# A change to a kernel

A Trainium2 kernel in raw Bass. Each change is traced through the code before it is run; then its result is given, and at the end why.

## The inputs

From the reference program:

~~~python
kernel_name = 'mk_flamingo_gated_d2_seqx_r4_af06a6'
~~~

The reference program's inputs, by name, type and shape:

~~~text
x: float32 [2, 1024, 256]
ctx_2048: float32 [2, 77, 512]
mask_BxS2_if0: int32 [2, 77]
g_xattn: float32 [2]
g_ffn: float32 [2]
L0_xattn_W_in: float32 [256, 256]
L0_xattn_b_in: float32 [256]
L0_xattn_g_res: float32 [256]
L0_xattn_g_init: float32 [512]
L0_ffn_Wr: float32 [256, 8]
L0_ffn_br: float32 [8]
L0_ffn_W1: float32 [8, 256, 1024]
L0_ffn_b1: float32 [8, 1024]
L0_ffn_W2: float32 [8, 1024, 256]
L0_ffn_b2: float32 [8, 256]
L1_xattn_w_qkv: float32 [768, 256]
L1_xattn_w_proj: float32 [256, 256]
L1_xattn_b_proj: float32 [256]
L1_ffn_gate_w: float32 [32, 256]
L1_ffn_w1: float32 [32, 256, 192]
L1_ffn_w3: float32 [32, 256, 192]
L1_ffn_w2: float32 [32, 192, 256]
L1_ffn_e_bias: float32 [32]
~~~

## The kernel

This version passes the check below. Parts that the changes do not touch are left out, as marked.

~~~python
from contextlib import ExitStack, contextmanager
import numpy as np
import concourse.bass as bass
from concourse import mybir
F32 = mybir.dt.float32
BF16 = mybir.dt.bfloat16
U32 = mybir.dt.uint32
I32 = mybir.dt.int32
ALU = mybir.AluOpType
ACT = mybir.ActivationFunctionType
AX = mybir.AxisListType
P = 128
B, S, D = 2, 1024, 256
DK = D // P
NTOK = B * S
NTILE = NTOK // P
TPB = S // P
CL, CD = 77, 512
# ... lines 19 to 21 left out
E1, K1, I1 = 32, 4, 192
# ... lines 23 to 26 left out
HEADS, HD = 16, D // 16
# ... lines 28 to 30 left out
MT = 1 + TPB
# ... lines 32 to 45 left out
EARLY = 26
ATT0 = EARLY * W13_BYTES
class Memory:
    pass
class Chain:
    def __init__(self, eng, sem, carrier=None):
        self.eng, self.sem, self.base, self.k, self.it, self.per, self.carrier = eng, sem, 0, 0, None, 0, carrier
    def __call__(self, ins):
        self.k += 1
        ins.then_inc(self.sem, 1)
        at = self.base + self.k
        self.eng.wait_ge(self.sem, at if self.it is None else self.it * self.per + at)
        if self.carrier is not None:
            self.eng.sem_inc(self.carrier, 1)
    @contextmanager
    def turns(self, it, per, times):
        self.base, self.k, self.it, self.per = self.base + self.k, 0, it, per
        yield
        assert self.k == per, (self.k, per)
        self.base, self.k, self.it = self.base + per * times, 0, None
def tile_loop(eng, n, ring, body):
    for j in range(ring + 1):
        body(j, j % ring, j // ring, j == 0, False)
    turns = (n - 2 - ring) // ring
    with eng.Fori(1, 1 + turns) as t:
        for u in range(ring):
# ... lines 72 to 77 stand in the diff
    v.tensor_tensor(tmp[1], stats[:, :, 1], stats[:, :, 4], ALU.subtract)
    ch(v.tensor_tensor(tmp[2], stats[:, :, 2], stats[:, :, 5], ALU.add))
    v.tensor_scalar(mean, tmp[0], 0.5, None, ALU.mult)
    ch(v.tensor_tensor(tmp[3], tmp[1], tmp[1], ALU.mult))
    ch(v.tensor_scalar(tmp[2], tmp[2], 1.0 / n, None, ALU.mult))
    ch(v.scalar_tensor_tensor(var, tmp[3], 0.25, tmp[2], ALU.mult, ALU.add))
    ch(v.tensor_scalar(ve, var, eps, None, ALU.add))
def make_env(nc, ctx, a, out):
    e = Memory()
    e.nc, e.a, e.out = nc, a, out
    def sb(name, shape, dt=F32):
        return ctx.enter_context(nc.sbuf_tensor(name, shape, dt))
    e.used = []
    def new_semaphore(name):
        e.used.append(nc.alloc_semaphore(name=name))
        return e.used[-1]
    e.sem = new_semaphore
    e.w0_in, e.w13_in, e.w2_in = (ctx.enter_context(nc.semaphore(n)) for n in ("w0_in", "w13_in", "w2_in"))
    e.x = sb("x_resident", [P, NTILE, D])
    e.arena = sb("arena", [P, ARENA // 4])
    e.scr = sb("scratch", [P, NTILE * D])
    e.ident = sb("ident", [P, P])
    e.identb = sb("identb", [P, P], BF16)
    e.earlier = sb("earlier", [P, P], BF16)
    e.onesb = sb("onesb", [P, P], BF16)
    e.iota = sb("iota", [P, P])
    e.iota_p = sb("iota_p", [P, 1])
    e.steps = sb("steps", [P, NTILE])
    e.stats = sb("stats", [P, NTILE, 6])
    e.mean = sb("mean", [P, NTILE])
    e.rstd = sb("rstd", [P, NTILE])
# ... lines 109 to 112 left out
    e.tg = sb("tanh_gates", [P, 4])
    e.ebias = sb("ebias", [P, E1])
# ... lines 115 to 118 left out
    e.xg = sb("xg", [P, RING1, D])
    e.ysb = sb("ysb", [P, RING1, D])
    e.icol = sb("icol", [P, 4, K1], U32)
    e.ps = ctx.enter_context(nc.psum_tensor("ps", [P, 8, HB], F32))
    def dram(name, shape, dt=F32):
        return nc.dram_tensor(name, shape, dt, kind="Internal").ap()
    e.xn = [dram("xn0", [NTOK, D]), dram("xn1", [NTOK, D])]
# ... lines 126 to 128 left out
    def carve(off, shape, dt=F32, base=e.arena):
        n = int(np.prod(shape))
        words = n * (2 if dt == BF16 else 4) // 4
        v = base[:].rearrange("p a b -> p (a b)") if len(base.shape) == 3 else base[:]
        v = v[:, off // 4: off // 4 + words]
        if dt != F32:
            v = v.bitcast(dt)
        if len(shape) == 2:
            v = v.rearrange("p (a b) -> p a b", b=shape[1])
        if len(shape) == 3:
            v = v.rearrange("p (a b c) -> p a b c", b=shape[1], c=shape[2])
        if len(shape) == 4:
            v = v.rearrange("p (a b c d) -> p a b c d", b=shape[1], c=shape[2], d=shape[3])
        return v
    e.carve = carve
    e.w1 = carve(W1_0, [E0, DK, H0])
    e.w2 = carve(W2_0, [E0, HK0, D])
    e.w13 = carve(0, [E1, DK, 2 * I1])
# ... lines 147 to 150 left out
    e.ctx = carve(o, [B, CD])[0:CL]; o += B * CD * 4
    e.b1T = carve(o, [E0 * HK0]); o += E0 * HK0 * 4
    e.wr = carve(o, [DK, E0]); o += DK * E0 * 4
    e.br = carve(o, [E0]); o += E0 * 4
    e.free0 = o
    e.dep = carve(o, [B, D]); o += B * D * 4
    e.plug = carve(o, [NTOK], BF16); o += NTOK * 2
    e.winT = carve(o, [DK, D]); o += DK * D * 4
# ... lines 159 to 161 left out
    e.bproj = carve(o, [D]); o += D * 4
    e.gateT = carve(o, [DK, E1])
    return e
def prepare(e):
    nc, a, ps = e.nc, e.a, e.ps
    sem = e.sem
# ... lines 168 to 198 left out
    turn = []
# ... lines 200 to 212 left out
    with nc.Block() as block:
# ... lines 214 to 262 left out
        def _(pe):
            pe.wait_ge(consts, 1)
            pe.wait_ge(small_in, 16 * (N_SMALL - 1))
            for n, (src, rows, dst, scale) in enumerate(turn):
                if n >= 4:
                    pe.wait_ge(tr_done, n - 3)
                nc.tensor.transpose(ps[:, n % 4, 0:rows], src, e.ident[0:rows, 0:rows]).then_inc(tr_raw, 1)
            pe.wait_ge(lens_ready, 1)
            nc.tensor.matmul(ps[0:CL, 4, 0:B], tri[0:CL, :], lens[0:CL, :], start=True, stop=True).then_inc(bidx_raw, 1)
# ... lines 272 to 274 left out
            for b in range(B):
                pe.wait_ge(at_ready, b + 1)
                for h in range(S // HB):
                    if b == 0:
                        pe.wait_ge(tr_done, len(turn))
# ... lines 280 to 283 left out
        def _(act):
            act.wait_ge(small_in, 16 * (N_SMALL - 1))
            nc.scalar.activation(e.tg[:], g4, ACT.Tanh)
            for n, (src, rows, dst, scale) in enumerate(turn):
                act.wait_ge(tr_raw, n + 1)
                if scale is None:
                    nc.scalar.activation(dst, ps[:, n % 4, 0:rows], ACT.Copy).then_inc(tr_done, 1)
                else:
                    nc.scalar.activation(dst, ps[:, n % 4, 0:rows], ACT.Copy, scale=scale).then_inc(tr_done, 1)
            act.wait_ge(var_ready, 1)
            nc.scalar.activation(e.std[:], e.ve[:], ACT.Sqrt).then_inc(std_ready, 1)
            act.wait_ge(var_ready, 2)
            nc.scalar.activation(e.std[:], e.ve[:], ACT.Sqrt).then_inc(std_ready, 1)
            act.wait_ge(var_ready, 3)
            nc.scalar.activation(cm[0:CL, 6, :], cm[0:CL, 5, :], ACT.Sqrt).then_inc(std_ready, 1)
        @block.vector
        def _(dve):
# ... lines 301 to 313 left out
            v.tensor_scalar(e.ve[:], e.tmp[:, 1, :], RMS_EPS, None, ALU.add).then_inc(var_ready, 1)
# ... lines 315 to 323 left out
            v.tensor_tensor(c[5], c[0], c[6], ALU.add).then_inc(var_ready, 1)
            dve.wait_ge(std_ready, 3)
            ch(v.reciprocal(c[7], c[6]))
            for b in range(B):
                v.scalar_tensor_tensor(u[0:CL, b, :], e.ctx[:, b, 0:D], cm[0:CL, 7, b:b + 1], ginit[0:CL, :], ALU.mult, ALU.mult).then_inc(u_ready, 1)
            v.tensor_copy(lens[0:CL, :], lens_i[0:CL, :]).then_inc(lens_ready, 1)
            dve.wait_ge(bidx_raw, 1)
            ch(v.tensor_scalar(bidx[0:CL, :], ps[0:CL, 4, 0:B], -1.0, None, ALU.add))
            ch(v.tensor_scalar(wrap[0:CL, :], bidx[0:CL, :], 0.0, float(S), ALU.is_lt, ALU.mult))
            ch(v.tensor_tensor(bidx[0:CL, :], bidx[0:CL, :], wrap[0:CL, :], ALU.add))
            for b in range(B):
                dve.wait_ge(dep_raw, b + 1)
                ch(v.tensor_tensor(e.dep[0:CL, b, :], ps[0:CL, 5 + b, 0:D], bin_[0:CL, :], ALU.add))
            dve.wait_ge(consts, 1)
            for b in range(B):
                row = e.plug[0:CL, b * S:(b + 1) * S]
                v.tensor_scalar(at[0:CL, :], iota_t[0:CL, :], bidx[0:CL, b:b + 1], None, ALU.is_equal).then_inc(at_ready, 1)
# ... lines 341 to 343 left out
                count = ps[0:CL, 2:4, :].rearrange("p a b -> p (a b)")
                ch(v.tensor_tensor_scan(count, at[0:CL, :], at[0:CL, :], 0.0, ALU.add, ALU.max))
                ch(v.tensor_scalar(at[0:CL, :], count, -1.0, 0.0, ALU.add, ALU.max))
                ch(v.tensor_scalar(row, at[0:CL, :], float(CL - 1), None, ALU.min))
def depool_mixer(e):
# ... lines 349 to 399 stand in the diff
    wr = (e.wr, e.gateT)[layer]
    nm = f"rt{layer}_"
    xn_ready, xT_raw, xT_ready = sem(nm + "xn_ready"), sem(nm + "xT_raw"), sem(nm + "xT_ready")
    lg_raw, lg_done, step = sem(nm + "lg_raw"), sem(nm + "lg_done"), sem(nm + "step")
    var_ready, std_ready = sem(nm + "var"), sem(nm + "std")
    U = 4
    stored = [sem(nm + f"xn_stored{u}") for u in range(U)]
    xn = e.carve(0, [U, D], base=e.scr)
    xT = e.carve(U * D * 4, [U, DK, P], base=e.scr)
    e.logits = e.carve(2 * U * D * 4, [NTILE, ne], base=e.scr)
    TURNS = NTILE // U
    with nc.Block() as block:
        @block.vector
        def _(dve):
            v = nc.vector
            ch = Chain(dve, step)
            moments(ch, nc, e.stats, D, e.mean[:], e.var[:], e.ve[:], [e.tmp[:, n, :] for n in range(4)], LN_EPS)
            v.engine_nop().then_inc(var_ready, 1)
# ... lines 418 to 444 stand in the diff
            nc.scalar.activation(e.std[:], e.ve[:], ACT.Sqrt).then_inc(std_ready, 1)
            with act.Fori(0, TURNS) as t:
                for u in range(U):
                    act.wait_ge(xT_raw, t * U + u + 1)
                    nc.scalar.activation(xT[:, u, :, :].rearrange("p k t -> p (k t)"), ps[:, u, 0:D], ACT.Copy).then_inc(xT_ready, 1)
        @block.sync
        def _(sp):
            with sp.Fori(0, TURNS) as t:
                for u in range(U):
                    i = t * U + u
                    sp.wait_ge(xn_ready, i + 1)
                    sp.dma_start(e.xn[layer][bass.ds(i * P, P), :], xn[:, u, :]).then_inc(stored[u], 16)
            for u in range(U):
# ... lines 458 to 475 stand in the diff
    nm = f"ro{layer}_"
    step, act_in, act_out = sem(nm + "step"), sem(nm + "act_in"), sem(nm + "act_out")
    mask_ready, rank_raw, first_ready, first_raw = sem(nm + "mask"), sem(nm + "rank_raw"), sem(nm + "first"), sem(nm + "first_raw")
    pick_ready, pick_used, token_raw = sem(nm + "pick_ready"), sem(nm + "pick_used"), sem(nm + "token_raw")
    pool_step = sem(nm + "pool_step")
    if layer == 0:
        free = [[e.arena, e.free0, TOP]]
    else:
        done = 2 * 4 * D * 4
        ring = RING1 * D * 4
        free = [[e.scr, 0, done], [e.scr, done + NTILE * E1 * 4, NTILE * D * 4], [e.xg, 0, ring], [e.ysb, 0, ring]]
# ... lines 487 to 493 left out
    N = NTILE * ne
# ... lines 495 to 510 left out
    ex = buf([NTILE, K0]); tot = buf([NTILE])
# ... lines 512 to 514 left out
    with nc.Block() as block:
        if layer == 1:
            @block.sync
            def _(sp):
                for x in range(W2_TOP, E1):
                    load_w2(e, sp, x)
        @block.gpsimd
        def _(pool):
            nc.gpsimd.iota(token, pattern=[[P, NTILE], [0, kk]], base=0, channel_multiplier=1, allow_small_or_imprecise_dtypes=True).then_inc(pool_step, 1)
        @block.scalar
        def _(act):
            act.wait_ge(act_in, 1)
            if layer == 0:
                nc.scalar.activation(ex, ex, ACT.Exp).then_inc(act_out, 1)
            else:
                nc.scalar.activation(sig, e.logits, ACT.Exp, scale=-1.0).then_inc(act_out, 1)
        @block.vector
        def _(dve):
# ... lines 533 to 552 left out
            v.tensor_tensor(maskb, maskb if kk > 2 else chosen[:, 0], chosen[:, kk - 1], ALU.add).then_inc(mask_ready, 1)
            if layer == 0:
                v.tensor_tensor(ex, top[:, :, 0:kk], bc(top[:, :, 0], kk), ALU.subtract).then_inc(act_in, 1)
# ... lines 556 to 605 left out
        def _(pe):
            pe.wait_ge(mask_ready, 1)
            m = maskb.rearrange("p i e -> p (i e)")
            nc.tensor.matmul(ps[:, 0, 0:N], e.earlier[:], m, start=True, stop=True).then_inc(rank_raw, 1)
            nc.tensor.matmul(ps[:, 1, 0:N], e.onesb[:], m, start=True, stop=True).then_inc(rank_raw, 1)
            pe.wait_ge(first_ready, 1)
            nc.tensor.transpose(ps[0:1, 2, 0:P], first, e.ident[:]).then_inc(first_raw, 1)
            def pick(q, u, begin, end):
                pe.wait_ge(pick_ready, q + 1)
                ins = nc.tensor.matmul(ps[:, 3, 0:nt], row_is[:, u, :], col_is[:, u, :], start=begin, stop=end)
                ins.then_inc(token_raw if end else pick_used, 1)
            for u in range(W):
                pick(u, u, u == 0, False)
            with pe.Fori(1, NQ // W - 1) as t:
                for u in range(W):
                    pick(t * W + u, u, False, False)
            for q in range(NQ - W, NQ):
                pick(q, q % W, False, q == NQ - 1)
def gather_tiles(e, layer, block, gathered, x_turned):
# ... lines 625 to 628 left out
    def _(pool):
        icol = e.icol[:].rearrange("p a b -> p (a b)")
        def body(j, r, turn, first, last):
            if not (isinstance(j, int) and j < ring):
                pool.wait_ge(x_turned, j + (1 - ring))
            nc.gpsimd.tensor_copy(icol[:, r:r + 1], e.token_u[:, bass.ds(j, 1)]).then_inc(icol_ready, 1)
            pool.wait_ge(icol_ready, j + 1)
            pool.sem_inc(carrier, 1)
            pool.indirect_dma_start(out=e.xg[:, r, :], out_offset=None, in_=e.xn[layer],
                                    in_offset=bass.IndirectOffsetOnAxis(ap=icol[:, r:r + 1], axis=0)).then_inc(gathered[r], 16)
        for j in range(ring):
            body(j, j, 0, j == 0, False)
        turns = (nt - ring) // ring
        with pool.Fori(1, 1 + turns) as t:
            for u in range(ring):
                body(t * ring + u, u, t, False, False)
        for j in range(ring * (1 + turns), nt):
            body(j, j % ring, j // ring, False, False)
def experts0(e):
    nc, ps, sem = e.nc, e.ps, e.sem
    gathered = [sem(f"e0_gathered{r}") for r in range(RING0)]
    x_turned, xT_ready = sem("e0_x_turned"), sem("e0_xT_ready")
# ... lines 651 to 653 left out
    xT = e.carve(0, [DK, P], base=e.scr)
# ... lines 655 to 659 left out
    with nc.Block() as block:
        gather_tiles(e, 0, block, gathered, x_turned)
        @block.tensor
        def _(pe):
# ... lines 664 to 669 left out
            def down(j):
                ex = pe.value_load(e.expert[0:1, bass.ds(j, 1)], min_val=0, max_val=E0 - 1)
# ... lines 672 to 677 left out
            def body(j, r, turn, first, last):
                ex = pe.value_load(e.expert[0:1, bass.ds(j, 1)], min_val=0, max_val=E0 - 1)
# ... lines 680 to 697 left out
        def _(act):
            def copy_x(j):
                act.wait_ge(x_turned, j + 1)
                nc.scalar.activation(xT.rearrange("p k t -> p (k t)"), ps[:, XB, 0:D], ACT.Copy).then_inc(xT_ready, 1)
            def body(j, r, turn, first, last):
                for n in range(HH):
                    act.wait_ge(h_raw, j * HH + n + 1)
                    nc.scalar.activation(h[:, n * HB:(n + 1) * HB], ps[:, HB0 + n, :], ACT.Copy).then_inc(h_copied, 1)
                if not last:
                    copy_x(j + 1)
            copy_x(0)
            tile_loop(act, NT0, RING0, body)
        @block.vector
        def _(dve):
            v = nc.vector
            def out(j, r, turn, fresh):
                ex = dve.value_load(e.expert[0:1, bass.ds(j, 1)], min_val=0, max_val=E0 - 1)
                if not fresh:
                    dve.wait_ge(y_stored[r], turn * 16)
                dve.wait_ge(y_raw, j + 1)
                v.tensor_tensor(e.ysb[:, r, :], ps[:, YB, 0:D], e.b2bc[:, ex, :], ALU.add).then_inc(y_ready, 1)
            def body(j, r, turn, first, last):
                if not first:
                    out(j - 1, (r - 1) % RING0, turn if r else turn - 1, isinstance(j, int) and j <= RING0)
                ex = dve.value_load(e.expert[0:1, bass.ds(j, 1)], min_val=0, max_val=E0 - 1)
                for k in range(HK0):
                    if k % HALF == 0:
                        dve.wait_ge(h_turned, j * HH + k // HALF + 1)
                    v.tensor_scalar(hT[:, k, :], ps[:, TB + k // HALF, (k % HALF) * P:(k % HALF + 1) * P],
                                    e.b1T[:, bass.ds(ex * HK0 + k, 1)], 0.0, ALU.add, ALU.max).then_inc(hT_ready, 1)
# ... lines 728 to 730 left out
        def _(sp):
            def body(j, r, turn, first, last):
                sp.wait_ge(y_ready, j + 1)
                sp.dma_start(e.y[0][bass.ds(j * P, P), :], e.ysb[:, r, :]).then_inc(y_stored[r], 16)
            tile_loop(sp, NT0, RING0, body)
            for r in range(RING0):
                sp.wait_ge(y_stored[r], 16 * ((NT0 - 1 - r) // RING0 + 1))
def experts1(e):
    nc, ps, sem = e.nc, e.ps, e.sem
    gathered = [sem(f"e1_gathered{r}") for r in range(RING1)]
    x_turned, xT_ready = sem("e1_x_turned"), sem("e1_xT_ready")
    gu_raw, silu_ready, a_ready, a_turned, aT_ready = (sem("e1_" + n) for n in ("gu_raw", "silu_ready", "a_ready", "a_turned", "aT_ready"))
# ... lines 743 to 745 left out
    xT = e.carve(o, [2, DK, P], base=e.scr); o += 2 * DK * P * 4
# ... lines 747 to 754 left out
    with nc.Block() as block:
        gather_tiles(e, 1, block, gathered, x_turned)
        @block.tensor
        def _(pe):
            def turn_x(j, r, turn):
                pe.wait_ge(gathered[r], turn * 16 + 16)
# ... lines 761 to 763 left out
            def gate_up(j, r, ex):
                pe.wait_ge(xT_ready, j + 1)
# ... lines 766 to 773 left out
            def down(j, r):
                ex = expert(j)
                if at_least(j, 2):
                    pe.wait_ge(y_ready, j - 1)
                pe.wait_ge(aT_ready, j + 1)
                for k in range(2):
                    last = nc.tensor.matmul(ps[:, YB + r % 2, 0:D], aT[0:IH, r % 2, k, :], e.w2b[0:IH, ex, k, :], start=(k == 0), stop=(k == 1))
                last.then_inc(y_raw, 1)
            def expert(j):
                return pe.value_load(e.expert[0:1, bass.ds(j, 1)], min_val=0, max_val=E1 - 1)
            def body(j, r, turn, first, last):
# ... lines 785 to 787 left out
                if isinstance(j, int) and j == 2:
                    pe.wait_ge(e.w2_in, 16 * E1)
                if at_least(j, 2):
                    down(j - 2, (r - 2) % RING1)
                if before(j, NT1 - 2):
                    turn_x(j + 2, (r + 2) % RING1, turn + (r + 2) // RING1)
            for j in range(2):
                turn_x(j, j, 0)
            pe.wait_ge(e.w13_in, 32 * E1)
            tile_loop(pe, NT1, RING1, body)
            turn_hidden(NT1 - 1, (NT1 - 1) % RING1)
            for j in (NT1 - 2, NT1 - 1):
                down(j, j % RING1)
        @block.scalar
        def _(act):
            def copy_x(j, r):
                act.wait_ge(x_turned, j + 1)
                nc.scalar.activation(xT[:, r % 2].rearrange("p k t -> p (k t)"), ps[:, XB + r % 2, 0:D], ACT.Copy).then_inc(xT_ready, 1)
            def copy_hidden(j, r):
# ... lines 807 to 809 left out
                nc.scalar.activation(aT[0:IH, r % 2].rearrange("p k t -> p (k t)"), ps[0:IH, TB + r % 2, 0:2 * P], ACT.Copy).then_inc(aT_ready, 1)
            def body(j, r, turn, first, last):
# ... lines 812 to 814 left out
                nc.scalar.activation(silu[:, r % 2], ps[:, GB + r % 2, 0:I1], ACT.Silu).then_inc(silu_ready, 1)
# ... lines 816 to 824 left out
        def _(dve):
            v = nc.vector
            def out(j, r, turn):
                if at_least(j, RING1):
                    dve.wait_ge(y_stored[r], turn * 16)
                dve.wait_ge(y_raw, j + 1)
                v.tensor_copy(e.ysb[:, r, :], ps[:, YB + r % 2, 0:D]).then_inc(y_ready, 1)
            def body(j, r, turn, first, last):
                dve.wait_ge(silu_ready, j + 1)
                if at_least(j, 2):
                    dve.wait_ge(a_turned, j - 1)
                v.tensor_tensor(act_in[:, r % 2], ps[:, GB + r % 2, I1:2 * I1], silu[:, r % 2], ALU.mult).then_inc(a_ready, 1)
                if at_least(j, 2):
                    out(j - 2, (r - 2) % RING1, turn if r >= 2 else turn - 1)
            tile_loop(dve, NT1, RING1, body)
            for j in (NT1 - 2, NT1 - 1):
                out(j, j % RING1, j // RING1)
        @block.sync
        def _(sp):
            def body(j, r, turn, first, last):
                sp.wait_ge(y_ready, j + 1)
                sp.dma_start(e.y[1][bass.ds(j * P, P), :], e.ysb[:, r, :]).then_inc(y_stored[r], 16)
            tile_loop(sp, NT1, RING1, body)
            for r in range(RING1):
                sp.wait_ge(y_stored[r], 16 * ((NT1 - 1 - r) // RING1 + 1))
def combine(e, layer):
    nc, sem = e.nc, e.sem
    kk = (K0, K1)[layer]
    nm = f"co{layer}_"
    U = 4
    got = [sem(nm + f"got{u}") for u in range(U)]
    icol_ready, carrier, added, step = sem(nm + "icol_ready"), sem(nm + "carrier"), sem(nm + "added"), sem(nm + "step")
    stored = sem(nm + "stored")
    yg = e.carve(0, [U, kk, D], base=e.scr)
    TURNS = NTILE // U
    last_layer = layer == 1
    with nc.Block() as block:
        @block.gpsimd
        def _(pool):
            def body(t, u, wait):
                i = t * U + u
                if wait:
                    pool.wait_ge(added, i - (U - 1))
                nc.gpsimd.tensor_copy(e.icol[:, u, 0:kk], e.slot_u[:, i, 0:kk]).then_inc(icol_ready, 1)
                pool.wait_ge(icol_ready, i + 1)
                pool.sem_inc(carrier, 1)
                for k in range(kk):
                    pool.indirect_dma_start(out=yg[:, u, k, :], out_offset=None, in_=e.y[layer],
                                            in_offset=bass.IndirectOffsetOnAxis(ap=e.icol[:, u, k:k + 1], axis=0)).then_inc(got[u], 16)
            for u in range(U):
                body(0, u, False)
            with pool.Fori(1, TURNS) as t:
                for u in range(U):
                    body(t, u, True)
        @block.vector
        def _(dve):
            v = nc.vector
            ch = Chain(dve, step)
            with dve.Fori(0, TURNS) as t:
                with ch.turns(t, U * kk, TURNS):
                    for u in range(U):
                        i = t * U + u
                        dve.wait_ge(got[u], t * (16 * kk) + 16 * kk)
                        ch(v.tensor_scalar(yg[:, u, 0, :], yg[:, u, 0, :], e.gate[:, i, 0:1], None, ALU.mult))
                        for k in range(1, kk):
                            ch(v.scalar_tensor_tensor(yg[:, u, 0, :], yg[:, u, k, :], e.gate[:, i, k:k + 1], yg[:, u, 0, :], ALU.mult, ALU.add))
                        v.scalar_tensor_tensor(e.x[:, i, :], yg[:, u, 0, :], e.tg[:, 2 + layer:3 + layer], e.x[:, i, :], ALU.mult, ALU.add).then_inc(added, 1)
                        if not last_layer:
                            dve.wait_ge(added, i + 1)
                            v.bn_stats(e.stats[:, i, :], e.x[:, i, :])
        @block.sync
        def _(sp):
            if last_layer:
                o = e.out.rearrange("b (t p) d -> p (b t) d", p=P)
                with sp.Fori(0, NTILE) as i:
                    sp.wait_ge(added, i + 1)
                    sp.dma_start(o[:, i, :], e.x[:, i, :]).then_inc(stored, 16)
                sp.wait_ge(stored, 16 * NTILE)
def attention_buffers(e):
# ... lines 904 to 919 left out
    e.neg = e.neg_all[:, 0:3 * GH * TPB // 2].rearrange("p (n h t) -> p n h t", n=3, h=GH)
    e.rec = buf([TPB // 2, GH])
    e.sums = buf([TPB // 2, GH, HD + 1])
    e.att = e.carve(0, [NTILE, D], base=e.scr)
def project_qkv(e):
    nc, ps, sem, a = e.nc, e.ps, e.sem, e.a
    step, var_ready, std_ready = sem("qkv_step"), sem("qkv_var"), sem("qkv_std")
    xn_ready, xT_raw, xT_ready, v_raw, v_done = (sem("qkv_" + n) for n in ("xn_ready", "xT_raw", "xT_ready", "v_raw", "v_done"))
    unit_raw, part0, left1, part1, unit_done = (sem("qkv_" + n) for n in ("unit_raw", "part0", "left1", "part1", "unit_done"))
    c_raw, stored = sem("qkv_c_raw"), [sem(f"qkv_stored{n}") for n in range(4)]
    U = 4
# ... lines 931 to 934 left out
    UB = 4
    with nc.Block() as block:
        def chunks(eng, body):
            with eng.Fori(0, B) as b, eng.Fori(0, CH // B) as h:
# ... lines 939 to 946 stand in the diff
            def body(b, h, c):
                for n in range(4):
                    sp.wait_ge(unit_done, c * 4 + (5 + n))
                    if n < 2:
                        dst = qp[n, :, :, bass.ds(c * HB, HB)]
                    else:
                        dst = kp[n - 2, :, b, :, bass.ds(h * HB + CL, HB)]
                    sp.dma_start(dst, e.parts[:, n, :, :]).then_inc(stored[n], 16)
# ... lines 955 to 960 stand in the diff
                nc.tensor.transpose(ps[:, UB + n, 0:CL], e.ctx[:, n // DK, (n % DK) * P:(n % DK + 1) * P], e.ident[0:CL, 0:CL]).then_inc(unit_raw, 1)
            def body(b, h, c):
                for u in range(U):
                    pe.wait_ge(xn_ready, c * U + u + 1)
                    for k in range(DK):
                        last = nc.tensor.transpose(ps[:, u % 2, k * P:(k + 1) * P], e.xn_a[:, u, k * P:(k + 1) * P], e.ident[:])
                    last.then_inc(xT_raw, 1)
                    pe.wait_ge(xT_ready, c * U + u + 1)
# ... lines 969 to 979 left out
        def _(act):
            act.wait_ge(var_ready, 1)
            nc.scalar.activation(e.std[:], e.ve[:], ACT.Sqrt).then_inc(std_ready, 1)
            def first_part(n, w, scale):
                nc.scalar.activation(e.parts[:, n, 0, 0:w], ps[:, UB + n, 0:w], ACT.Copy, scale=scale).then_inc(part0, 1)
            def second_part(n, w):
                nc.scalar.activation(e.parts[:, n, 1, 0:w], e.left[:, n, 0:w], ACT.Copy).then_inc(part1, 1)
# ... lines 987 to 992 left out
            def body(b, h, c):
                for u in range(U):
                    act.wait_ge(xT_raw, c * U + u + 1)
                    nc.scalar.activation(e.xT_a[:, :, u * P:(u + 1) * P], ps[:, u % 2, 0:D].rearrange("p (k t) -> p k t", k=DK), ACT.Copy).then_inc(xT_ready, 1)
                for n in range(4):
                    act.wait_ge(unit_raw, c * 4 + (5 + n))
                    act.wait_ge(stored[n], c * 16 + 16)
# ... lines 1000 to 1005 left out
        def _(dve):
# ... lines 1007 to 1014 left out
            dve.sem_inc(v_done, 2)
            def split(n, at, w, scale):
                dve.wait_ge(part0, at)
                v.scalar_tensor_tensor(e.left[:, n, 0:w], ps[:, UB + n, 0:w], scale, e.parts[:, n, 0, 0:w], ALU.mult, ALU.subtract).then_inc(left1, 1)
            def third(n, at, w):
                dve.wait_ge(part1, at)
                v.tensor_tensor(e.parts[:, n, 2, 0:w], e.left[:, n, 0:w], e.parts[:, n, 1, 0:w], ALU.subtract).then_inc(unit_done, 1)
# ... lines 1022 to 1025 left out
            def body(b, h, c):
                for u in range(U):
                    i = c * U + u
                    v.tensor_scalar(e.xn_a[:, u, :], e.x[:, i, :], e.mean[:, bass.ds(i, 1)], e.rstd[:, bass.ds(i, 1)], ALU.subtract, ALU.mult).then_inc(xn_ready, 1)
                for u in range(U):
                    dve.wait_ge(v_raw, c * U + u + 1)
                    v.tensor_copy(e.v_all[:, b, h * U + (1 + u), :], ps[:, 2 + u % 2, 0:D]).then_inc(v_done, 1)
                for n in range(4):
                    split(n, c * 4 + (5 + n), HB, SCALE[n // 2])
                for n in range(4):
                    third(n, c * 4 + (5 + n), HB)
            chunks(dve, body)
def load_w2(e, eng, ex):
    eng.dma_start(e.w2b[0:IH, ex, :, :], e.a["L1_ffn_w2"][ex].rearrange("(k p) d -> p k d", p=IH)).then_inc(e.w2_in, 16)
def load_w13(e, eng, ex):
    eng.dma_start(e.w13[:, ex, :, 0:I1], e.a["L1_ffn_w1"][ex].rearrange("(k p) i -> p k i", p=P)).then_inc(e.w13_in, 16)
    eng.dma_start(e.w13[:, ex, :, I1:2 * I1], e.a["L1_ffn_w3"][ex].rearrange("(k p) i -> p k i", p=P)).then_inc(e.w13_in, 16)
STEPS = 2 * MT
HT = TPB // 2
MAXES = 2 * GH * HT
LATE, NEXT, AHEAD = 0, 1, 2
HALF_AT, PREV_AT = MT + 1, 1
INVERT = 3
SPREAD = (2, 3, 4, 4, 3, 4, 3, 4, 4, 3, 3, 4, 4, 3, 4, 4, 4, 4)
SPLIT_AT = {LATE: 5, NEXT: 14}
# ... lines 1051 to 1053 left out
def attend(e):
    nc, ps, sem = e.nc, e.ps, e.sem
    loaded = [sem(f"at_loaded{u}") for u in range(2)]
# ... lines 1057 to 1061 left out
    step, carrier = sem("at_step"), sem("at_carrier")
# ... lines 1063 to 1115 left out
    with nc.Block() as block:
        @block.sync
        def _(sp):
            qv = e.qp.rearrange("c (g h r) t -> c g r h t", h=GH, r=HD)
            kv = e.kp.rearrange("c (g h r) b t -> c g r h b t", h=GH, r=HD)
            def load(g, u):
                b, gg = batch_of(g)
                for n, (cq, ck) in enumerate(zip(QB, KB)):
                    rows = slice(n * HD, (n + 1) * HD)
                    sp.dma_start(e.q_aug[u][rows, 0, :, :], qv[cq, gg, :, :, bass.ds(b * S, HB)]).then_inc(loaded[u], 16)
                    sp.dma_start(e.k_aug[u][rows, :, 0:KEYS], kv[ck, gg, :, :, b, :]).then_inc(loaded[u], 16)
                for n, cq in enumerate(QB):
                    sp.dma_start(e.q_aug[u][n * HD:(n + 1) * HD, 1, :, :], qv[cq, gg, :, :, bass.ds(b * S + HB, HB)]).then_inc(q2_loaded[u], 16)
# ... lines 1129 to 1201 left out
        def _(pe):
# ... lines 1203 to 1232 left out
            def weigh(g, u, s):
                mt = s % MT
                k0, rows = key_rows(mt)
# ... lines 1236 to 1242 left out
            def score(g, u, s, h):
                c, mt = divmod(s, MT)
                k0, rows = key_rows(mt)
# ... lines 1246 to 1307 left out
        def _(act):
# ... lines 1309 to 1318 left out
            def body(g, u, first, last):
                odds.at(misc_before(g))
                for s in range(STEPS):
                    rows = key_rows(s % MT)[1]
                    for h in range(GH):
# ... lines 1324 to 1326 left out
                        nc.scalar.activation(e.prob[s % 2][0:rows, h, :], ps[0:rows, SB + (s * GH + h) % NSB, :], ACT.Exp).then_inc(p_ready, 1)
# ... lines 1328 to 1343 left out
        def _(dve):
# ... lines 1345 to 1361 left out
            def invert(count, use):
# ... lines 1363 to 1365 left out
                v.reciprocal(e.rec, e.sums[:, :, :, HD]).then_inc(half_inverted, 1)
# ... lines 1367 to 1372 left out
            def body(g, u, first, last):
                odds.at(misc_before(g))
                before = maxima_before(g)
                for s in range(STEPS):
# ... lines 1377 to 1391 left out
                    for what, which, n in order:
# ... lines 1393 to 1395 left out
                        if what == "ctx":
# ... lines 1397 to 1409 left out
            groups(dve, body)
            invert(NGRP * 2, odds.next())
def next_of(g, u):
    return (g + 1 - (1 - u)) // 2
def project_out(e):
# ... lines 1415 to 1421 stand in the diff
        @block.sync
        def _(sp):
            for ex in range(EARLY, E1):
                load_w13(e, sp, ex)
            for ex in range(W2_TOP):
                load_w2(e, sp, ex)
        @block.gpsimd
        def _(pool):
# ... lines 1430 to 1472 stand in the diff
        attention_buffers(e)
        for stage, *args in ((prepare,), (depool_mixer,), (router, 0), (route, 0), (experts0,), (combine, 0)):
            stage(e, *args)
        nc.clear_and_free_semaphores(e.used)
        nc.all_engine_barrier()
# ... lines 1478 to 1480 left out
NAMES = ("x", "ctx_2048", "mask_BxS2_if0", "g_xattn", "g_ffn", "L0_xattn_W_in", "L0_xattn_b_in", "L0_xattn_g_res", "L0_xattn_g_init",
         "L0_ffn_Wr", "L0_ffn_br", "L0_ffn_W1", "L0_ffn_b1", "L0_ffn_W2", "L0_ffn_b2", "L1_xattn_w_qkv", "L1_xattn_w_proj",
         "L1_xattn_b_proj", "L1_ffn_gate_w", "L1_ffn_w1", "L1_ffn_w3", "L1_ffn_w2", "L1_ffn_e_bias")
def kernel(**inputs):
# ... lines 1485 to 1489 left out
    out = nc.dram_tensor("out", (B, S, D), F32, kind="ExternalOutput").ap()
    flamingo_block(nc, out, **aps)
    return run_bass_kernel_spmd(nc, [arrays], core_ids=[0]).results[0]["out"]
~~~

## The check

Each version is built for the chip and then run in the instruction-level simulator with its race detector on. The run must end, and the outputs must be finite and agree with the reference within bounds. A version can fail by a data race, a semaphore race, a deadlock, NaN or inf, wrong values, a read of memory that it has not written, or a refusal by the build. The simulator fills memory that was never written with NaN and refuses most reads of bytes that still belong to an earlier tile. The race detector takes semaphore waits and drains, with what follows from them, as order. Queue order serves between TensorE's matmuls and transposes, except in the row-tile case below; on another engine it does not order a compute instruction's write after an earlier compute instruction's read, whatever the distance. It also counts as data races, when nothing orders them, two engines on one PSUM bank and 32-partition quadrant, reads included; two matmuls from different row tiles of one tiling mode into one bank and quadrant; and two Pool instructions in which different Q7 cores both read or both write the same 16 partitions, the cores being counted from each operand's start partition. A wait on an engine's compute instruction covers its earlier compute instructions. Most reads of SBUF or PSUM bytes last written under another tensor's name are refused, padding included.

## Change 1, to the kernel above

~~~diff
--- before.py
+++ after.py
@@ -72,6 +72,12 @@
             body(t * ring + (1 + u), (1 + u) % ring, t + (1 + u) // ring, False, False)
     for j in range(1 + ring + turns * ring, n):
         body(j, j % ring, j // ring, False, j == n - 1)
+def skewed(eng, turns, ahead, behind):
+    ahead(0)
+    with eng.Fori(0, turns - 1) as t:
+        ahead(t + 1)
+        behind(t)
+    behind(turns - 1)
 def moments(ch, nc, stats, n, mean, var, ve, tmp, eps):
     v = nc.vector
     v.tensor_tensor(tmp[0], stats[:, :, 1], stats[:, :, 4], ALU.add)
@@ -349,51 +355,67 @@
     nc, ps, sem = e.nc, e.ps, e.sem
     xn_ready, xT_raw, xT_ready = sem("mix_xn_ready"), sem("mix_xT_raw"), sem("mix_xT_ready")
     mixed_raw, x_new = sem("mix_raw"), sem("mix_x_new")
+    oh_ready = sem("mix_oh_ready")
     U = 4
+    TURNS = NTILE // U
     xn = e.carve(0, [U, D], base=e.scr)
-    oh = e.carve(U * D * 4, [U, P], base=e.scr)
-    xT = e.carve(U * (D + P) * 4, [U, DK, P], base=e.scr)
+    xT = e.carve(U * D * 4, [U, DK, P], base=e.scr)
+    oh = e.carve(2 * U * D * 4, [U, P], base=e.scr)
     with nc.Block() as block:
-        def loop(eng, body):
-            with eng.Fori(0, B) as b, eng.Fori(0, TPB // U) as h:
-                for u in range(U):
-                    body[0](b, h, u, b * TPB + h * U + u, b * (TPB // U) + h)
-                if len(body) > 1:
-                    for u in range(U):
-                        body[1](b, h, u, b * TPB + h * U + u, b * (TPB // U) + h)
         @block.vector
         def _(dve):
             v = nc.vector
+            dve.sem_inc(xT_raw, U)
             dve.sem_inc(x_new, U)
-            def norm(b, h, u, i, t):
-                v.tensor_scalar(xn[:, u, :], e.x[:, i, :], e.mean[:, bass.ds(i, 1)], e.rstd[:, bass.ds(i, 1)], ALU.subtract, ALU.mult)
-                v.tensor_scalar(oh[0:CL, u, :], e.plug[0:CL, bass.ds(i * P, P)], e.iota_p[0:CL, :], None, ALU.is_equal).then_inc(xn_ready, 1)
-            def mix(b, h, u, i, t):
-                dve.wait_ge(mixed_raw, i + 1)
-                v.scalar_tensor_tensor(e.x[:, i, :], ps[:, 4 + u, 0:D], e.tg[:, 0:1], e.x[:, i, :], ALU.mult, ALU.add).then_inc(x_new, 1)
-                dve.wait_ge(x_new, i + (U + 1))
-                v.bn_stats(e.stats[:, i, :], e.x[:, i, :])
-            loop(dve, (norm, mix))
+            def norm(t):
+                for u in range(U):
+                    i = t * U + u
+                    dve.wait_ge(xT_raw, i + 1)
+                    v.tensor_scalar(xn[:, u, :], e.x[:, i, :], e.mean[:, bass.ds(i, 1)], e.rstd[:, bass.ds(i, 1)], ALU.subtract, ALU.mult).then_inc(xn_ready, 1)
+            def patches(t):
+                for u in range(U):
+                    v.tensor_scalar(oh[0:CL, u, :], e.plug[0:CL, bass.ds((t * U + u) * P, P)], e.iota_p[0:CL, :], None, ALU.is_equal).then_inc(oh_ready, 1)
+            def mix(t):
+                for u in range(U):
+                    i = t * U + u
+                    dve.wait_ge(mixed_raw, i + 1)
+                    v.scalar_tensor_tensor(e.x[:, i, :], ps[:, 4 + u, 0:D], e.tg[:, 0:1], e.x[:, i, :], ALU.mult, ALU.add).then_inc(x_new, 1)
+                for u in range(U):
+                    i = t * U + u
+                    dve.wait_ge(x_new, i + (U + 1))
+                    v.bn_stats(e.stats[:, i, :], e.x[:, i, :])
+            norm(0)
+            with dve.Fori(0, TURNS - 1) as t:
+                patches(t)
+                norm(t + 1)
+                mix(t)
+            patches(TURNS - 1)
+            mix(TURNS - 1)
         @block.tensor
         def _(pe):
-            def turn(b, h, u, i, t):
-                pe.wait_ge(xn_ready, i + 1)
-                for k in range(DK):
-                    last = nc.tensor.transpose(ps[:, u, k * P:(k + 1) * P], xn[:, u, k * P:(k + 1) * P], e.ident[:])
-                last.then_inc(xT_raw, 1)
-            def mix(b, h, u, i, t):
-                pe.wait_ge(xT_ready, i + 1)
-                pe.wait_ge(x_new, i + 1)
-                for k in range(DK):
-                    nc.tensor.matmul(ps[:, 4 + u, 0:D], xT[:, u, k, :], e.winT[:, k, :], start=(k == 0), stop=False)
-                nc.tensor.matmul(ps[:, 4 + u, 0:D], oh[0:CL, u, :], e.dep[0:CL, b, :], start=False, stop=True).then_inc(mixed_raw, 1)
-            loop(pe, (turn, mix))
+            def turn(t):
+                for u in range(U):
+                    pe.wait_ge(xn_ready, t * U + u + 1)
+                    for k in range(DK):
+                        last = nc.tensor.transpose(ps[:, u, k * P:(k + 1) * P], xn[:, u, k * P:(k + 1) * P], e.ident[:])
+                    last.then_inc(xT_raw, 1)
+            def mix(t):
+                for u in range(U):
+                    i = t * U + u
+                    pe.wait_ge(xT_ready, i + 1)
+                    pe.wait_ge(oh_ready, i + 1)
+                    pe.wait_ge(x_new, i + 1)
+                    for k in range(DK):
+                        nc.tensor.matmul(ps[:, 4 + u, 0:D], xT[:, u, k, :], e.winT[:, k, :], start=(k == 0), stop=False)
+                    nc.tensor.matmul(ps[:, 4 + u, 0:D], oh[0:CL, u, :], e.dep[0:CL, t // (TPB // U), :], start=False, stop=True).then_inc(mixed_raw, 1)
+            skewed(pe, TURNS, turn, mix)
         @block.scalar
         def _(act):
-            def copy(b, h, u, i, t):
-                act.wait_ge(xT_raw, i + 1)
-                nc.scalar.activation(xT[:, u, :, :].rearrange("p k t -> p (k t)"), ps[:, u, 0:D], ACT.Copy).then_inc(xT_ready, 1)
-            loop(act, (copy,))
+            with act.Fori(0, TURNS) as t:
+                for u in range(U):
+                    i = t * U + u
+                    act.wait_ge(xT_raw, i + (U + 1))
+                    nc.scalar.activation(xT[:, u, :, :].rearrange("p k t -> p (k t)"), ps[:, u, 0:D], ACT.Copy).then_inc(xT_ready, 1)
 def router(e, layer):
     nc, ps, sem = e.nc, e.ps, e.sem
     ne = (E0, E1)[layer]
@@ -418,27 +440,22 @@
             dve.wait_ge(std_ready, 1)
             ch(v.reciprocal(e.rstd[:], e.std[:]))
             dve.sem_inc(lg_done, U)
-            def norm(t, u, wait):
-                if wait:
-                    dve.wait_ge(stored[u], t * 16)
-                i = t * U + u
-                v.tensor_scalar(xn[:, u, :], e.x[:, i, :], e.mean[:, bass.ds(i, 1)], e.rstd[:, bass.ds(i, 1)], ALU.subtract, ALU.mult).then_inc(xn_ready, 1)
-            def logit(t, u):
-                i = t * U + u
-                dve.wait_ge(lg_raw, i + 1)
-                if layer == 0:
-                    v.tensor_tensor(e.logits[:, i, :], ps[:, 4 + u, 0:ne], e.br, ALU.add).then_inc(lg_done, 1)
-                else:
-                    v.tensor_copy(e.logits[:, i, :], ps[:, 4 + u, 0:ne]).then_inc(lg_done, 1)
-            for u in range(U):
-                norm(0, u, False)
-            for u in range(U):
-                logit(0, u)
-            with dve.Fori(1, TURNS) as t:
-                for u in range(U):
-                    norm(t, u, True)
-                for u in range(U):
-                    logit(t, u)
+            def norm(t):
+                for u in range(U):
+                    i = t * U + u
+                    if not isinstance(t, int):
+                        dve.wait_ge(stored[u], t * 16)
+                        dve.wait_ge(xT_raw, i - (U - 1))
+                    v.tensor_scalar(xn[:, u, :], e.x[:, i, :], e.mean[:, bass.ds(i, 1)], e.rstd[:, bass.ds(i, 1)], ALU.subtract, ALU.mult).then_inc(xn_ready, 1)
+            def logit(t):
+                for u in range(U):
+                    i = t * U + u
+                    dve.wait_ge(lg_raw, i + 1)
+                    if layer == 0:
+                        v.tensor_tensor(e.logits[:, i, :], ps[:, 4 + u, 0:ne], e.br, ALU.add).then_inc(lg_done, 1)
+                    else:
+                        v.tensor_copy(e.logits[:, i, :], ps[:, 4 + u, 0:ne]).then_inc(lg_done, 1)
+            skewed(dve, TURNS, norm, logit)
         @block.scalar
         def _(act):
             act.wait_ge(var_ready, 1)
@@ -458,18 +475,20 @@
                 sp.wait_ge(stored[u], 16 * TURNS)
         @block.tensor
         def _(pe):
-            with pe.Fori(0, TURNS) as t:
+            def turn(t):
                 for u in range(U):
                     pe.wait_ge(xn_ready, t * U + u + 1)
                     for k in range(DK):
                         last = nc.tensor.transpose(ps[:, u, k * P:(k + 1) * P], xn[:, u, k * P:(k + 1) * P], e.ident[:])
                     last.then_inc(xT_raw, 1)
+            def logit(t):
                 for u in range(U):
                     pe.wait_ge(xT_ready, t * U + u + 1)
                     pe.wait_ge(lg_done, t * U + u + 1)
                     for k in range(DK):
                         last = nc.tensor.matmul(ps[:, 4 + u, 0:ne], xT[:, u, k, :], wr[:, k, :], start=(k == 0), stop=(k == DK - 1))
                     last.then_inc(lg_raw, 1)
+            skewed(pe, TURNS, turn, logit)
 def route(e, layer):
     nc, ps, sem = e.nc, e.ps, e.sem
     ne, kk, nt = ((E0, K0, NT0), (E1, K1, NT1))[layer]
@@ -939,8 +958,6 @@
                 body(b, h, b * (CH // B) + h)
         @block.sync
         def _(sp):
-            for ex in range(EARLY):
-                load_w13(e, sp, ex)
             for n in range(4):
                 sp.wait_ge(unit_done, n + 1)
                 sp.dma_start(kp[n % DK, :, n // DK, :, 0:CL], e.parts[:, n, :, 0:CL]).then_inc(stored[n], 16)
@@ -955,6 +972,10 @@
             chunks(sp, body)
             for n in range(4):
                 sp.wait_ge(stored[n], 16 * (CH + 1))
+        @block.gpsimd
+        def _(pool):
+            for ex in range(EARLY):
+                load_w13(e, pool, ex)
         @block.tensor
         def _(pe):
             for n in range(4):
@@ -1415,7 +1436,8 @@
     nc, ps, sem, a = e.nc, e.ps, e.sem, e.a
     in_ready, aT_raw, aT_ready, o_raw, biased, x_new = (sem("pj_" + n) for n in ("in_ready", "aT_raw", "aT_ready", "o_raw", "biased", "x_new"))
     U = 4
-    rows = sums = e.xg[:]
+    rows = e.xg[:]
+    sums = e.carve(ATT0, [U, D])
     aT = e.ysb[:].rearrange("p u (k t) -> p u k t", k=DK)
     TURNS = NTILE // U
     with nc.Block() as block:
@@ -1430,43 +1452,50 @@
             with pool.Fori(0, TURNS) as t:
                 for u in range(U):
                     i = t * U + u
-                    pool.wait_ge(x_new, i + 1)
+                    pool.wait_ge(aT_raw, i + 1)
                     pool.sem_inc(biased, 1)
                     nc.gpsimd.tensor_copy(rows[:, u, :], e.att[:, i, :]).then_inc(in_ready, 1)
         @block.tensor
         def _(pe):
-            with pe.Fori(0, TURNS) as t:
+            def turn(t):
                 for u in range(U):
                     pe.wait_ge(in_ready, t * U + u + 1)
                     for k in range(DK):
                         last = nc.tensor.transpose(ps[:, u, k * P:(k + 1) * P], rows[:, u, k * P:(k + 1) * P], e.ident[:])
                     last.then_inc(aT_raw, 1)
+            def project(t):
                 for u in range(U):
                     pe.wait_ge(aT_ready, t * U + u + 1)
+                    pe.wait_ge(x_new, t * U + u + 1)
                     for k in range(DK):
                         last = nc.tensor.matmul(ps[:, 4 + u, 0:D], aT[:, u, k, :], e.wprojT[:, k, :], start=(k == 0), stop=(k == DK - 1))
                     last.then_inc(o_raw, 1)
+            skewed(pe, TURNS, turn, project)
         @block.scalar
         def _(act):
             with act.Fori(0, TURNS) as t:
                 for u in range(U):
-                    act.wait_ge(aT_raw, t * U + u + 1)
+                    act.wait_ge(aT_raw, t * U + u + (U + 1))
                     nc.scalar.activation(aT[:, u, :, :].rearrange("p k t -> p (k t)"), ps[:, u, 0:D], ACT.Copy).then_inc(aT_ready, 1)
         @block.vector
         def _(dve):
             v = nc.vector
             step = sem("pj_step")
-            ch = Chain(dve, step)
             dve.sem_inc(x_new, U)
+            dve.sem_inc(aT_raw, U)
             with dve.Fori(0, TURNS) as t:
-                with ch.turns(t, U, TURNS):
-                    for u in range(U):
-                        i = t * U + u
-                        dve.wait_ge(o_raw, i + 1)
-                        ch(v.tensor_tensor(sums[:, u, :], ps[:, 4 + u, 0:D], e.bproj, ALU.add))
-                        v.scalar_tensor_tensor(e.x[:, i, :], sums[:, u, :], e.tg[:, 1:2], e.x[:, i, :], ALU.mult, ALU.add).then_inc(x_new, 1)
-                        dve.wait_ge(x_new, i + (U + 1))
-                        v.bn_stats(e.stats[:, i, :], e.x[:, i, :])
+                for u in range(U):
+                    i = t * U + u
+                    dve.wait_ge(o_raw, i + 1)
+                    v.tensor_tensor(sums[:, u, :], ps[:, 4 + u, 0:D], e.bproj, ALU.add).then_inc(step, 1)
+                for u in range(U):
+                    i = t * U + u
+                    dve.wait_ge(step, i + 1)
+                    v.scalar_tensor_tensor(e.x[:, i, :], sums[:, u, :], e.tg[:, 1:2], e.x[:, i, :], ALU.mult, ALU.add).then_inc(x_new, 1)
+                for u in range(U):
+                    i = t * U + u
+                    dve.wait_ge(x_new, i + (U + 1))
+                    v.bn_stats(e.stats[:, i, :], e.x[:, i, :])
 def flamingo_block(nc, out, **inputs):
     with ExitStack() as ctx:
         e = make_env(nc, ctx, inputs, out)
~~~

### Trace

1. The diff, hunk by hunk.
- `skewed`: new helper, order ahead(0), then for each t ahead(t+1), behind(t), then behind(turns-1).
- `depool_mixer`: scratch reordered to xn, xT, oh; new `oh_ready`; `xT_raw` preset to U=4, as `x_new` already was; DVE and PE skewed; ACT waits `i + (U + 1)`.
- `router`: DVE and PE skewed; `norm` gains a wait on `xT_raw`.
- `project_qkv`: the EARLY weight loads move from sync to gpsimd.
- `project_out`: `sums` moves from `e.xg` to arena bytes at ATT0; Pool waits `aT_raw` instead of `x_new`; PE is skewed and gains a wait on `x_new`; `aT_raw` is preset to 4; DVE is split into three passes.

2. Loop counts. NTOK=2048, NTILE=16, U=4, TURNS=4. `skewed` runs ahead 0, then (1,0), (2,1), (3,2), then behind 3. DVE in the mixer runs norm 0, then patches t, norm t+1, mix t for t=0..2, then patches 3, mix 3. Every tile is visited once. In `router`, `norm(0)` is called with an int and skips its waits; the others take a register t and wait for `stored[u] >= t * 16`, the earlier store. The counts agree.

3. Mixer scratch. xn takes 4*256*4=4096 bytes, xT the next 4*2*128*4=4096, and oh starts at 8192 and takes 2048. They do not overlap, and e.scr holds 16 KiB. The router's views use the same name and place xT at the same offset.

4. Presets. Could `xT_raw` be met by different increments? DVE's `dve.sem_inc(xT_raw, U)` comes before norm(0), which waits for 1 to 4. PE adds its first only after `xn_ready >= 1`, which follows the preset. ACT's wait for tile 0 is 5, reached only by PE's first increment. The order is fixed. For `aT_raw` Pool's first wait of 1 needs the preset, and PE's increments follow Pool's `in_ready`. Closed as well.

5. Mixer xn reuse. Tile 4 goes into xn[:,0] after `dve.wait_ge(xT_raw, 5)`, preset 4 plus the transposes of tile 0. PE has then read xn[:,0]. The write is ordered.

6. Mixer PSUM banks 0 to 3. Tile 0 is transposed into ps[:,0,0:256]. ACT reads it after `act.wait_ge(xT_raw, 5)` and then raises `xT_ready`. With the old loop, PE waited `xT_ready` for tiles 0 to 3 in mix before turning tile 4 into bank 0. Now turn(1) precedes mix(0). What holds tile 4's transpose back until ACT has read bank 0? PE's only wait is `pe.wait_ge(xn_ready, t * U + u + 1)`, that is 5. DVE's fifth increment comes from norm(1), whose only new wait is `xT_raw >= 5`, raised by PE itself. DVE has not run mix(0) by then, so it holds no `mixed_raw` that could imply `xT_ready`. PE has waited for no `xT_ready` at all. ACT's read of bank 0 and PE's write of bank 0 both hang only on the transposes of tile 0, with nothing between them. The Trainium skill's PSUM page says that PE write against ScalarE read on one bank and quadrant collides and is not arbitrated; the race detector needs an order and there is none. This is a failure on the first trip.

7. The middle and last trips. At t=1, PE turns tiles 8 to 11 having waited `xT_ready` up to 4 from mix(0), while ACT's reads for tiles 4 to 7 are covered only by `xT_ready` 5 to 8, waited in mix(1) afterwards. At t=2, tiles 12 to 15 are in the same state against ACT's reads of 8 to 11. Every trip is open.

8. Mixer xT. ACT copies tile 4 into xT[:,0] after `xT_raw >= 9`, that is, after turn(1)'s first transpose. PE reads xT[:,0] for tile 0 in mix(0), after turn(1) in its queue. Does ACT wait for `mixed_raw` or anything that follows mix(0)? Its body holds only the `xT_raw` wait. Earlier, PE order placed matmul 0 before transpose 4, so that wait covered it; now it does not. A second unordered pair, which may even feed tile 4's data to tile 0.

9. Mixer oh and banks 4 to 7. patches(1) writes oh after DVE's mix(0) waited `mixed_raw` for 1 to 4, whose last matmul read oh. PE's mix waits `x_new >= i + 1`, with preset 4, so bank 4 is rewritten for tile 4 only after DVE's update of tile 0. DVE's bn_stats waits `x_new >= i + 5`, its own update. These close.

10. Router. PE turn(1) again waits only `xn_ready`; norm(1) waits `stored` (sync's DMA) and `xT_raw >= i - 3`, tile 0's transposes for i=4. Neither involves ACT. Banks 0 to 3 and xT have the same two holes. The logits banks are held by `lg_done` with its preset.

11. `project_qkv`. Pool's DMAs of experts 0 to 25 fill arena bytes below ATT0, plain F32 copies that Pool may issue. `w13_in` is waited for only as a full total, 32*32, in `experts1`, so who issues does not matter to it.

12. `project_out` turn and aT. Pool writes rows[:,0] for tile 4 after `aT_raw >= 5`, so rows is safe. Bank 0 is not: PE waits `in_ready >= 5`, Pool waits no `aT_ready`. aT is open as in step 8, since ACT waits only `aT_raw`.

13. `sums` at ATT0. ATT0 is EARLY * W13_BYTES and e.w13 starts at arena byte 0 with 2*384*4=3072 bytes per expert in F32, so expert 26 begins there if W13_BYTES is that size. sums takes 4096 bytes, experts 26 and part of 27. In the same block, sync issues `for ex in range(EARLY, E1): load_w13(e, sp, ex)` with no wait printed before it. DVE's writes of sums and those DMAs are unordered, and a late sums write would spoil weights. The definition of W13_BYTES is left out; the finding does not rest on it.

14. Weighing. Nothing blocks: PE's turn(1) needs DVE norm(1), which needs only turn(0). No semaphore fault appears. The first stage changed, `depool_mixer`, has an unordered pair on every schedule: PE's transpose of tile 4 into bank 0 against ACT's copy of tile 0. Stale or mixed values could follow, but the detector should meet the access first. The forecast is a data race.

Verdict before the run: it fails with a data race (chance of passing: 3 in 100).

### Result

The version failed with a data race.

~~~text
PsumBankConflict: PSUM bank conflict (core 0): PE WRITE(ps) and the earlier Activation READ(ps) both use PSUM bank 0, partitions 0-31, and nothing orders them: the earlier instruction is Activation instruction #28 and engine PE is only synchronized with Activation instructions through #27.
Prior Instruction I-774 : ACT Activation wait:S[mix_xT_raw]>=R[Activation_tmp_771] out=[dt.float32@scratch_set+1024:[[4096, 128], [1, 256]]] in=[dt.float32@ps_set:[[4096, 128], [1, 256]], 0, 1, 0] func=ActivationFunctionType.Copy  update:S[mix_xT_ready]++1
Current Instruction I-675 :  PE Matmult wait:S[mix_xn_ready]>=R[PE_tmp_672] out=[dt.float32@ps_set:[[4096, 128], [1, 128]]] in=[dt.float32@ident_set:[[128, 128], [1, 128]], dt.float32@scratch_set:[[4096, 128], [1, 128]]] start_tensor_calc=True stop_tensor_calc=True is_transpose=True tile_size=(128, 128) tile_position=(0, 0) 
~~~

## Trying a fix

Step 6 found it: I-675 is PE's tile 4 transpose into bank 0, and I-774 is Activation #28, while PE has reached #27. Steps 8, 10 and 12 name the sibling pairs, step 13 the overlap of sums. Waits on copies, consumers and a free destination are needed.

~~~diff
--- before.py
+++ after.py
@@ -396,4 +396,6 @@
             def turn(t):
                 for u in range(U):
+                    if not isinstance(t, int):
+                        pe.wait_ge(xT_ready, t * U + u - (U - 1))
                     pe.wait_ge(xn_ready, t * U + u + 1)
                     for k in range(DK):
@@ -416,4 +418,5 @@
                     i = t * U + u
                     act.wait_ge(xT_raw, i + (U + 1))
+                    act.wait_ge(x_new, i + 1)
                     nc.scalar.activation(xT[:, u, :, :].rearrange("p k t -> p (k t)"), ps[:, u, 0:D], ACT.Copy).then_inc(xT_ready, 1)
 def router(e, layer):
@@ -464,4 +467,5 @@
                 for u in range(U):
                     act.wait_ge(xT_raw, t * U + u + 1)
+                    act.wait_ge(lg_done, t * U + u + 1)
                     nc.scalar.activation(xT[:, u, :, :].rearrange("p k t -> p (k t)"), ps[:, u, 0:D], ACT.Copy).then_inc(xT_ready, 1)
         @block.sync
@@ -478,4 +482,6 @@
             def turn(t):
                 for u in range(U):
+                    if not isinstance(t, int):
+                        pe.wait_ge(xT_ready, t * U + u - (U - 1))
                     pe.wait_ge(xn_ready, t * U + u + 1)
                     for k in range(DK):
@@ -1438,5 +1444,5 @@
     U = 4
     rows = e.xg[:]
-    sums = e.carve(ATT0, [U, D])
+    sums = e.att
     aT = e.ysb[:].rearrange("p u (k t) -> p u k t", k=DK)
     TURNS = NTILE // U
@@ -1461,4 +1467,6 @@
                 for u in range(U):
                     pe.wait_ge(in_ready, t * U + u + 1)
+                    if not isinstance(t, int):
+                        pe.wait_ge(aT_ready, t * U + u - (U - 1))
                     for k in range(DK):
                         last = nc.tensor.transpose(ps[:, u, k * P:(k + 1) * P], rows[:, u, k * P:(k + 1) * P], e.ident[:])
@@ -1477,4 +1485,5 @@
                 for u in range(U):
                     act.wait_ge(aT_raw, t * U + u + (U + 1))
+                    act.wait_ge(x_new, t * U + u + 1)
                     nc.scalar.activation(aT[:, u, :, :].rearrange("p k t -> p (k t)"), ps[:, u, 0:D], ACT.Copy).then_inc(aT_ready, 1)
         @block.vector
@@ -1488,9 +1497,9 @@
                     i = t * U + u
                     dve.wait_ge(o_raw, i + 1)
-                    v.tensor_tensor(sums[:, u, :], ps[:, 4 + u, 0:D], e.bproj, ALU.add).then_inc(step, 1)
+                    v.tensor_tensor(sums[:, i, :], ps[:, 4 + u, 0:D], e.bproj, ALU.add).then_inc(step, 1)
                 for u in range(U):
                     i = t * U + u
                     dve.wait_ge(step, i + 1)
-                    v.scalar_tensor_tensor(e.x[:, i, :], sums[:, u, :], e.tg[:, 1:2], e.x[:, i, :], ALU.mult, ALU.add).then_inc(x_new, 1)
+                    v.scalar_tensor_tensor(e.x[:, i, :], sums[:, i, :], e.tg[:, 1:2], e.x[:, i, :], ALU.mult, ALU.add).then_inc(x_new, 1)
                 for u in range(U):
                     i = t * U + u
~~~

PE now turns tile i after the copy of tile i - 4, and ACT copies it after DVE consumed the matmul of tile i - 4; the presets of 4 pass the first trip. Each added wait needs only work queued earlier, so no cycle forms. DVE writes sums into the att tile that Pool has already read, at no extra space. What remains is a hidden fault in left-out lines, or in the Pool-issued weight loads. A pass is likely. Chance of passing: 85 in 100.

The patched version stopped with an error in the simulator.

~~~text
RuntimeError: Attempt to update semaphore #101 w13_in but it's being used by a software dma
~~~

### A second try, on top of the first

The bank conflict no longer appears, so the first cause held; a fault that it hid now shows. Change 1 moved the loads of experts 0 to 25 to Pool, whose DMAs are software ones. Their 52 increments of 16 go to `w13_in`. `project_out` still has sync issue `load_w13` for experts 26 to 31, 12 more increments on that semaphore. Semaphore #101 belongs to the software DMAs by then, and an update from another source is refused. The message names no issuer, but of the printed lines only those sync loads fit. The repair gives each kind its own semaphore: `w13_early` counts 32 * EARLY, `w13_in` the other 32 * (E1 - EARLY), and PE waits for both. Returning the loads to sync would undo the change; `load_w2` goes only through sync where printed.

~~~diff
--- before.py
+++ after.py
@@ -99,5 +99,5 @@
         return e.used[-1]
     e.sem = new_semaphore
-    e.w0_in, e.w13_in, e.w2_in = (ctx.enter_context(nc.semaphore(n)) for n in ("w0_in", "w13_in", "w2_in"))
+    e.w0_in, e.w13_in, e.w2_in, e.w13_early = (ctx.enter_context(nc.semaphore(n)) for n in ("w0_in", "w13_in", "w2_in", "w13_early"))
     e.x = sb("x_resident", [P, NTILE, D])
     e.arena = sb("arena", [P, ARENA // 4])
@@ -819,5 +819,6 @@
             for j in range(2):
                 turn_x(j, j, 0)
-            pe.wait_ge(e.w13_in, 32 * E1)
+            pe.wait_ge(e.w13_early, 32 * EARLY)
+            pe.wait_ge(e.w13_in, 32 * (E1 - EARLY))
             tile_loop(pe, NT1, RING1, body)
             turn_hidden(NT1 - 1, (NT1 - 1) % RING1)
@@ -1066,6 +1067,7 @@
     eng.dma_start(e.w2b[0:IH, ex, :, :], e.a["L1_ffn_w2"][ex].rearrange("(k p) d -> p k d", p=IH)).then_inc(e.w2_in, 16)
 def load_w13(e, eng, ex):
-    eng.dma_start(e.w13[:, ex, :, 0:I1], e.a["L1_ffn_w1"][ex].rearrange("(k p) i -> p k i", p=P)).then_inc(e.w13_in, 16)
-    eng.dma_start(e.w13[:, ex, :, I1:2 * I1], e.a["L1_ffn_w3"][ex].rearrange("(k p) i -> p k i", p=P)).then_inc(e.w13_in, 16)
+    landed = e.w13_early if ex < EARLY else e.w13_in
+    eng.dma_start(e.w13[:, ex, :, 0:I1], e.a["L1_ffn_w1"][ex].rearrange("(k p) i -> p k i", p=P)).then_inc(landed, 16)
+    eng.dma_start(e.w13[:, ex, :, I1:2 * I1], e.a["L1_ffn_w3"][ex].rearrange("(k p) i -> p k i", p=P)).then_inc(landed, 16)
 STEPS = 2 * MT
 HT = TPB // 2
~~~

Pool's 52 loads bring `w13_early` to 832 and sync's 12 bring `w13_in` to 192, and PE waits for exactly those before it reads the weights. No semaphore is then shared by both kinds. One more semaphore is held to the end. The remaining risks are a left-out line that waits for the old total, and stages after `project_out` starts that no run of this version has reached. A pass is likely. Chance of passing: 86 in 100.

The patched version passed the check.

The run confirms the patched version as a whole under the check; it was not run on a chip, and no hunk was tested alone. The patch cures both faults shown. `x_new` and `lg_done` order more than the matmul's read of xT: ACT also waits for DVE's update, in `project_out` after a pass of DVE over four tiles, which gives up some overlap. Pool keeps its loads, at the price of one more semaphore. Returning them to sync would have undone only that part of change 1. PE's old wait for 32 * E1 on one semaphore already counted every load, so splitting it answers the simulator's refusal; the runs do not show that a chip would go wrong there.

## Why change 1 failed

Before the change, `pe.wait_ge(xT_ready, i + 1)` in the mix of tiles 0 to 3 stood ahead of the next group's transposes and so covered ACT's reads of the banks. The rule comes from the check and its message. A chip would be harmed where the accesses overlap: the Trainium skill's PSUM page reports an error, unarbitrated, and wrong data for a ScalarE read against a TensorE write in one bank and quadrant.

The second rule comes from the simulator: a semaphore in use by a software DMA takes no update from another source, so here Pool's loads and sync's loads each get their own, and the consumer has to wait for both totals. The message does not tell when such a use ends.

The trace in hindsight. Step 6 decided the first failure, and its reading holds. The run stopped at the mixer's bank, so the xT overwrite (step 8), the router's and `project_out`'s copies of the holes (10, 12) and `sums` against the weight loads (13) were never seen failing. The patched version mends them all the same, by reasoning from the code.

Step 11 is wrong where it says that who issues does not matter to `w13_in`: it looked at the total and missed that sync adds to the semaphore after Pool has. Step 14's "No semaphore fault appears" is wrong for the same reason. That the first run ended on a data race is no support for it, since the race came earlier and hid the refusal.

Step 13 leans on the unprinted W13_BYTES, although it says that the finding does not rest on it.

To carry over. When a loop is software-pipelined so that a producer runs a group ahead, list the waits in the stage it now overtakes; the next write to each PSUM bank and buffer they protected must still be ordered after the reader's completion, by a wait on it, by another wait that implies it, or by an explicit drain. When DMAs move to another queue, list every other issuer that increments the same semaphore.
